# A change to a kernel

A Trainium2 kernel in raw Bass. Each change is traced through the code before it is run; then its result is given, and at the end why.

## The inputs

From the reference program:

~~~python
kernel_name = 'mk_gnn_ffn_d4_gnn_r32_4fab12'
~~~

The reference program's inputs, by name, type and shape:

~~~text
x: float32 [3125, 256]
src: int32 [50000]
dst: int32 [50000]
edge_weight: float32 [50000]
L0_gnn_W: float32 [4, 256, 64]
L0_gnn_att: float32 [4, 128]
L0_ffn_gate_w: float32 [256, 8]
L0_ffn_gate_b: float32 [8]
L0_ffn_W1: float32 [8, 256, 512]
L0_ffn_b1: float32 [8, 512]
L0_ffn_W2: float32 [8, 512, 256]
L0_ffn_b2: float32 [8, 256]
L1_gnn_W_u: float32 [8, 256]
L1_gnn_b_u: float32 [8]
L1_gnn_W_v: float32 [8, 256]
L1_ffn_attention_mask: float32 [8, 1, 1, 128]
L1_ffn_wr: float32 [256, 1]
L1_ffn_br: float32 [1]
L1_ffn_w1: float32 [256, 1024]
L1_ffn_b1: float32 [1024]
L1_ffn_w2: float32 [1024, 256]
L1_ffn_b2: float32 [256]
L2_gnn_fc_w: float32 [3, 256, 256]
L2_gnn_fc_b: float32 [3, 256]
L2_gnn_ch_w: float32 [3, 4, 64, 64]
L2_gnn_ch_b: float32 [3, 4, 64]
L2_gnn_mlp_w: float32 [256, 768]
L2_gnn_mlp_b: float32 [256]
L2_ffn_W_gat: float32 [256, 16]
L2_ffn_att_src: float32 [4, 4]
L2_ffn_att_dst: float32 [4, 4]
L2_ffn_b_gat: float32 [16]
L2_ffn_ln_gamma: float32 [16]
L2_ffn_ln_beta: float32 [16]
L2_ffn_W1: float32 [4, 256, 512]
L2_ffn_b1: float32 [4, 512]
L2_ffn_W2: float32 [4, 512, 256]
L2_ffn_b2: float32 [4, 256]
L2_ffn_edge_index: int32 [2, 32768]
L3_gnn_W1l: float32 [256, 512]
L3_gnn_W1r: float32 [256, 512]
L3_gnn_a1: float32 [4, 128]
L3_gnn_b1: float32 [512]
L3_gnn_W2l: float32 [512, 256]
L3_gnn_W2r: float32 [512, 256]
L3_gnn_a2: float32 [1, 256]
L3_gnn_b2: float32 [256]
L3_ffn_Wg: float32 [8, 256]
L3_ffn_bg: float32 [8]
L3_ffn_W1: float32 [8, 1024, 256]
L3_ffn_b1: float32 [8, 1024]
L3_ffn_W2: float32 [8, 256, 1024]
L3_ffn_b2: float32 [8, 256]
~~~

## The kernel

This version passes the check below. Parts that the changes do not touch are left out, as marked.

~~~python
from contextlib import ExitStack, contextmanager
import numpy as np
import concourse.bass as bass
from concourse import mybir
F32 = mybir.dt.float32
BF16 = mybir.dt.bfloat16
F32R = mybir.dt.float32r
I32 = mybir.dt.int32
ALU = mybir.AluOpType
ACT = mybir.ActivationFunctionType
AX = mybir.AxisListType
P = 128
# ... lines 13 to 115 left out
def sort_edges(nc, C, g, dst_rows, dst_cols, src_cols, w_cols):
# ... lines 117 to 119 left out
    with ExitStack() as outer:
# ... lines 121 to 132 left out
        with phase(nc) as ph:
# ... lines 134 to 146 left out
            with nc.Block() as block:
# ... lines 148 to 207 left out
                def _(act):
# ... lines 209 to 211 left out
                    with act.Fori(0, TURNS) as i:
                        for s in range(2):
                            hold(act, counted[s], i + 2, act_passed)
                            act.activation(counts[:, bass.ds(i * (2 * SUB) + s * SUB, SUB), :],
                                           psum[:, s, 0, 0:SUB * NT].rearrange("p (j l) -> p j l", j=SUB),
                                           ACT.Copy).then_inc(taken[s], 1)
# ... lines 218 to 458 left out
class Pass:
    def __init__(self, graph, source, target, feats, cols, heads, slope, score, inner, mask, dead=None,
# ... lines 461 to 463 left out
        self.target = target
        self.feats = feats
        self.cols = cols
        self.heads = heads
        self.slope = slope
        self.score = score
        self.inner = inner
        self.mask = mask
        self.target_ends = target_ends
        self.dead = dead
    def per_head(self, ap):
        if self.inner == "h":
            return ap.rearrange("p a (f h) -> p a f h", h=self.heads)
        return ap.rearrange("p a (h f) -> p a h f", h=self.heads)
    def spread(self, ap):
        each = self.feats // self.heads
        return wide(ap, 2, each) if self.inner == "h" else wide(ap, 3, each)
def weight_rows(nc, C, e, run_rows, last_state):
    g, F, K, R = e.graph, e.feats, SLOTS, e.graph.R
    RING, WR, SR = 12, 4, 6
    with phase(nc) as ph:
        G = ph.sb("G", [P, RING, K, F])
        weighed = ph.sb("weighed", [P, WR, K, F])
        state = ph.sb("state", [P, SR, F])
        psum = ph.ps("psum", [P, WR, 512])
        gathered, stored = ph.sem_ring("gathered", RING), ph.sem_ring("stored", SR)
        weighed_made, summed, state_made = ph.sem("weighed_made"), ph.sem("summed"), ph.sem("state_made")
        with nc.Block() as block:
            @block.gpsimd
            def _(pool):
                for r in range(R):
                    if r >= RING:
                        pool.wait_ge(weighed_made, r - RING + 1)
                    for k in range(K):
                        pool.indirect_dma_start(
                            out=G[:, r % RING, k, :], out_offset=None, in_=e.source,
                            in_offset=bass.IndirectOffsetOnAxis(ap=g.src[:, r * K + k:r * K + k + 1], axis=0)
                        ).then_inc(gathered[r % RING], 16)
            @block.scalar
            def _(act):
                for r in range(R):
                    act.wait_ge(gathered[r % RING], 16 * K * (r // RING + 1))
                    if r >= WR:
                        act.wait_ge(summed, r - WR + 1)
                    for k in range(K):
                        last = act.activation(weighed[:, r % WR, k, :], G[:, r % RING, k, :], ACT.Copy,
                                              scale=g.weight[:, r, k:k + 1])
                    last.then_inc(weighed_made, 1)
            @block.tensor
            def _(pe):
                for r in range(R):
                    pe.wait_ge(weighed_made, r + 1)
                    if r >= WR:
                        pe.wait_ge(state_made, r - WR + 1)
                    for k in range(K):
                        last = pe.matmul(psum[:, r % WR, 0:F], C.ident[:], weighed[:, r % WR, k, :],
                                         start=(k == 0), stop=(k == K - 1))
                    last.then_inc(summed, 1)
            @block.vector
            def _(v):
                for r in range(R):
                    v.wait_ge(summed, r + 1)
                    if r >= SR:
                        v.wait_ge(stored[r % SR], 16 * (r // SR))
                    if r == 0:
                        v.tensor_copy(state[:, 0, :], psum[:, 0, 0:F]).then_inc(state_made, 1)
                    else:
                        v.scalar_tensor_tensor(state[:, r % SR, :], state[:, (r - 1) % SR, :], g.cont[:, r:r + 1],
                                               psum[:, r % WR, 0:F], ALU.mult, ALU.add).then_inc(state_made, 1)
                    v.drain()
                v.tensor_copy(last_state[:], state[:, (R - 1) % SR, :])
            @block.sync
            def _(sp):
                for r in range(R):
                    sp.wait_ge(state_made, r + 1)
                    sp.dma_start(run_rows[:, r, :], state[:, r % SR, :]).then_inc(stored[r % SR], 16)
                for s in range(SR):
                    sp.wait_ge(stored[s], 16 * ((R - s + SR - 1) // SR))
def sum_rows(nc, C, e, run_rows, last_state, top):
    g, F, H, K, R = e.graph, e.feats, e.heads, SLOTS, e.graph.R
# ... lines 544 to 549 stand in the diff
        state = ph.sb("state", [P, SR, W])
        at_end = ph.sb("at_end", [P, R, H])
        target = ph.sb("target", [P, R, H])
        last_target = ph.sb("last_target", [P, H])
        score_e = ph.sb("score_e", [P, CH, K, H])
        score_x = ph.sb("score_x", [P, 2, CH, K + 1, H])
        dead = ph.sb("dead", [P, CH, K, H])
        best = ph.sb("best", [P, CH, H])
        lowered = ph.sb("lowered", [P, R, K])
        psum = ph.ps("psum", [P, PB, 512])
        power_banks = ph.ps("power", [P, 3, 512])
        power = power_banks[:, :, 0:CH * (K + 1) * H].rearrange("p b (s k h) -> p b s k h", s=CH, k=K + 1)
        ends_in, last_in = ph.sem("ends_in"), ph.sem("last_in")
        gathered, stored = ph.sem_ring("gathered", RING), ph.sem_ring("stored", SR)
        scored, powered, weighed_made, summed, state_made = (ph.sem(n) for n in (
            "scored", "powered", "weighed_made", "summed", "state_made"))
        with nc.Block() as block:
            @block.gpsimd
            def _(pool):
                pool.indirect_dma_start(
                    out=last_target[:], out_offset=None, in_=e.target,
                    in_offset=bass.IndirectOffsetOnAxis(ap=g.last_node[:, 0:1], axis=0)).then_inc(last_in, 16)
                for r in range(R):
                    if r >= RING:
                        pool.wait_ge(weighed_made, r - RING + 1)
                    for k in range(K):
                        pool.indirect_dma_start(
                            out=G[:, r % RING, k, :], out_offset=None, in_=e.source,
                            in_offset=bass.IndirectOffsetOnAxis(ap=g.src[:, r * K + k:r * K + k + 1], axis=0)
                        ).then_inc(gathered[r % RING], 16)
            @block.scalar
            def _(act):
                for c, (s, n) in enumerate(chunks):
                    act.wait_ge(scored, c + 1)
                    if c * CH >= WR:
                        act.wait_ge(summed, s + n - WR)
                    at = s % WR
# ... lines 587 to 592 stand in the diff
                    pe.wait_ge(weighed_made, r + 1)
                    if r >= PB:
                        pe.wait_ge(state_made, r - PB + 1)
                    for k in range(K):
                        last = pe.matmul(psum[:, r % PB, 0:W], C.ident[:], weighed[:, r % WR, k, :],
                                         start=(k == 0), stop=(k == K - 1))
                    last.then_inc(summed, 1)
            @block.vector
            def _(v):
                v.tensor_scalar(lowered[:], e.mask[:], 1.0, MASKED, ALU.subtract, ALU.mult)
                v.memset(top[:, 0, :], -MASKED / 10)
                v.wait_ge(ends_in, 16)
                v.wait_ge(last_in, 16)
                v.tensor_copy(at_end[:, R - 1, :], last_target[:])
                v.drain()
                for h in range(H):
                    v.tensor_tensor_scan(target[:, R - 1::-1, h], g.cont[:, R:0:-1], at_end[:, R - 1::-1, h],
                                         0.0, ALU.mult, ALU.add)
                v.drain()
                def score(c, s, n):
                    q, now = c % 2, score_e[:, 0:n]
                    v.drain()
                    for r in range(s, s + n):
                        v.wait_ge(gathered[r % RING], 16 * K * (r // RING + 1))
                    v.tensor_tensor(now, G[:, s % RING:s % RING + n, :, F:W], wide(target[:, s:s + n, :], 2, K), ALU.add)
                    v.drain()
                    v.scalar_tensor_tensor(now, now, e.slope, now, ALU.mult, ALU.max)
                    v.drain()
                    if e.dead is not None:
                        v.tensor_scalar(dead[:, 0:n], now, 0.0, e.dead, ALU.is_equal, ALU.mult)
                        v.drain()
                        v.tensor_tensor(now, now, dead[:, 0:n], ALU.add)
                        v.drain()
                    v.tensor_tensor(now, now, wide(lowered[:, s:s + n, :], 3, H), ALU.add)
                    v.drain()
                    v.tensor_reduce(best[:, 0:n], now.rearrange("p s k h -> p s h k"), AX.X, ALU.max)
                    v.drain()
                    for r in range(s, s + n):
                        v.scalar_tensor_tensor(top[:, r + 1, :], top[:, r, :], g.apart[:, r:r + 1], best[:, r - s],
                                               ALU.add, ALU.max)
                        v.drain()
                    if c >= 2:
                        v.wait_ge(powered, c - 1)
                    for r in range(s, s + n):
                        v.scalar_tensor_tensor(score_x[:, q, r - s, K], top[:, r, :], g.apart[:, r:r + 1],
                                               top[:, r + 1, :], ALU.add, ALU.subtract)
                    v.tensor_tensor(score_x[:, q, 0:n, 0:K], now, wide(top[:, s + 1:s + n + 1, :], 2, K),
                                    ALU.subtract).then_inc(scored, 1)
                def weigh(c, s, n):
                    v.wait_ge(powered, c + 1)
                    for r in range(s, s + n):
# ... lines 644 to 649 stand in the diff
                            v.wait_ge(stored[r % SR], 16 * (r // SR))
                        if r:
                            v.tensor_tensor(e.per_head(to[:, 0:F].unsqueeze(1)), e.per_head(of[:, 0:F].unsqueeze(1)),
                                            e.spread(power[:, c % 3, r - s, K:K + 1]), ALU.mult)
                            v.tensor_tensor(to[:, F:W], of[:, F:W], power[:, c % 3, r - s, K], ALU.mult)
                            v.drain()
                            v.wait_ge(summed, r + 1)
                            v.tensor_tensor(to, to, psum[:, r % PB, 0:W], ALU.add).then_inc(state_made, 1)
                        else:
                            v.wait_ge(summed, 1)
                            v.tensor_copy(to, psum[:, 0, 0:W]).then_inc(state_made, 1)
                        v.drain()
# ... lines 662 to 668 stand in the diff
                v.tensor_copy(last_state[:], state[:, (R - 1) % SR, :])
            @block.sync
            def _(sp):
                sp.dma_start(at_end[:], e.target_ends.rearrange("(p r) h -> p r h", p=P)).then_inc(ends_in, 16)
                for r in range(R):
                    sp.wait_ge(state_made, r + 1)
                    sp.dma_start(run_rows[:, r, :], state[:, r % SR, :]).then_inc(stored[r % SR], 16)
                for s in range(SR):
                    sp.wait_ge(stored[s], 16 * ((R - s + SR - 1) // SR))
def att_rows(nc, C, e, att, run_rows, last_state, top):
    g, F, H, K = e.graph, e.feats, e.heads, SLOTS
    R, W = g.R, F + H
    RING = 6
    TURNS, REST = divmod(R, RING)
    with phase(nc) as ph:
        stage = ph.sb("stage", [P, RING, K * 4], I32)
        G = ph.sb("G", [P, RING, K + 1, W])
        T = ph.sb("T", [P, RING, W])
        weighed = ph.sb("weighed", [P, K + 1, F])
        score_e = ph.sb("score_e", [P, RING, K + 1, H])
        score_x = ph.sb("score_x", [P, RING, K + 1, H])
        best = ph.sb("best", [P, 1, H])
        prob = ph.sb("prob", [P, RING, K + 2, H])
        lowered = ph.sb("lowered", [P, R, K])
        idx_in, gathered, consumed = (ph.sem_ring(n, RING) for n in ("idx_in", "gathered", "consumed"))
        scored, powered = ph.sem_ring("scored", RING), ph.sem_ring("powered", RING)
        state_ready, state_out, state_free = (ph.sem_ring(n, RING) for n in (
            "state_ready", "state_out", "state_free"))
        flipped, bent, attended, seen = (ph.sem_ring(n, 2) for n in ("flipped", "bent", "attended", "seen"))
        sp_passed, pool_passed, v_passed, act_passed, pe_passed = (ph.sem(n) for n in (
            "sp_passed", "pool_passed", "v_passed", "act_passed", "pe_passed"))
        bent_sb = ph.sb("bent_sb", [P, 2, DC, K, P])
        ident_k = ph.sb("ident_k", [P, K, P])
        have_ident = ph.sem("have_ident")
        psum_t = ph.ps("psum_t", [P, 2, DC, K, P])
        psum_e = ph.ps("psum_e", [P, 2, 512])
        idx_view = g.records.rearrange("(p r k) c -> p r (k c)", p=P, k=K)
        per_turn = 16 * (K + 1)
        with nc.Block() as block:
            @block.sync
            def _(sp):
                for s in range(RING):
                    sp.dma_start(stage[:, s, :], idx_view[:, s, :]).then_inc(idx_in[s], 16)
                def store_state(i, s):
                    to = (s + 1) % RING
                    hold(sp, state_ready[to], i + 1, sp_passed)
                    sp.dma_start(run_rows[:, bass.ds(i * RING + s, 1), :].rearrange("p o f -> p (o f)"),
                                 G[:, to, K, :]).then_inc(state_out[to], 16)
                def state_stored(i, s):
                    to = (s + 1) % RING
                    hold(sp, state_out[to], i * 16 + 16, state_free[to])
                def next_indices(i, s):
                    hold(sp, gathered[s], i * per_turn + per_turn, sp_passed)
                    sp.dma_start(stage[:, s, :], idx_view[:, bass.ds(i * RING + (RING + s), 1), :]
                                 .rearrange("p o c -> p (o c)")).then_inc(idx_in[s], 16)
                with sp.Fori(0, TURNS - 1) as i:
                    for s in range(RING):
                        next_indices(i, s)
                        store_state(i, s)
                        if s:
                            state_stored(i, s - 1)
                    state_stored(i, RING - 1)
                for s in range(RING):
                    if s < REST:
                        next_indices(TURNS - 1, s)
                    store_state(TURNS - 1, s)
                    if s:
                        state_stored(TURNS - 1, s - 1)
                state_stored(TURNS - 1, RING - 1)
                for s in range(REST):
                    store_state(TURNS, s)
                    state_stored(TURNS, s)
            @block.gpsimd
            def _(pool):
                def gather(i, s):
                    hold(pool, idx_in[s], i * 16 + 16, pool_passed)
                    hold(pool, consumed[s], i + 1, pool_passed)
                    for k in range(K):
                        pool.indirect_dma_start(
                            out=G[:, s, k, :], out_offset=None, in_=e.source,
# ... lines 749 to 760 left out
            def _(pe):
                pe.wait_ge(have_ident, 1)
                def flip(i, s):
# ... lines 764 to 766 left out
                    for b in range(DC):
                        pe.matmul(psum_t[:, q, b].rearrange("p k n -> p (k n)"), T[:, s, b * P:(b + 1) * P],
                                  ident_k[:].rearrange("p k n -> p (k n)"), start=True, stop=False)
                        for k in range(K):
                            last = pe.matmul(psum_t[:, q, b, k, :], G[:, s, k, b * P:(b + 1) * P], C.ident[:],
# ... lines 772 to 797 left out
            def _(act):
# ... lines 799 to 804 left out
                def power(i, s, n):
                    hold(act, scored[s], i + 1, act_passed)
                    act.activation(prob[:, s:s + n, 1:K + 2], score_x[:, s:s + n], ACT.Exp).then_inc(powered[s], 1)
# ... lines 808 to 818 left out
            def _(v):
# ... lines 820 to 822 left out
                v.memset(G[:, 0, K, :], 0.0)
# ... lines 824 to 830 left out
                def score(i, s, n):
# ... lines 832 to 837 left out
                    v.tensor_tensor(now, G[:, s:s + n, 0:K, F:W], wide(to, 2, K), ALU.add)
# ... lines 839 to 859 left out
                def weigh(i, s):
                    r, to = bass.ds(i * RING + s, 1), (s + 1) % RING
                    hold(v, powered[s], i + 1, v_passed)
                    v.tensor_tensor(prob[:, s, 0], prob[:, s, K + 1], G[:, s, K, F:W], ALU.mult)
                    v.tensor_tensor(e.per_head(weighed[:]), e.per_head(G[:, s, :, 0:F]),
# ... lines 865 to 867 left out
                    v.tensor_reduce(G[:, to, K, F:W], prob[:, s, 0:K + 1].rearrange("p k h -> p h k"), AX.X,
                                    ALU.add)
                    v.tensor_reduce(G[:, to, K, 0:F], weighed[:].rearrange("p k f -> p f k"), AX.X,
# ... lines 871 to 882 left out
                v.tensor_copy(last_state[:], G[:, R % RING, K, :])
def edge_pass(nc, C, e, att, finish):
    g, F, H, K = e.graph, e.feats, e.heads, SLOTS
    R = g.R
    soft = e.score != "weight"
    W = F + (H if soft else 0)
# ... lines 889 to 892 left out
    with ExitStack() as outer:
# ... lines 894 to 904 left out
        with phase(nc) as ph:
# ... lines 906 to 921 left out
            spread, topped, spread2, shifted, powered, carried = (ph.sem(n) for n in (
                "spread", "topped", "spread2", "shifted", "powered", "carried"))
            last_top = top[:, R, :]
            with nc.Block() as block:
# ... lines 926 to 932 left out
                def _(pe):
                    if soft:
# ... lines 935 to 943 left out
                        pe.wait_ge(powered, 1)
                        for h in range(H):
                            if e.inner == "h":
# ... lines 947 to 964 left out
                def _(act):
                    if soft:
                        act.wait_ge(shifted, 1)
                        act.activation(masked[:], masked[:], ACT.Exp, scale=-1.0)
                        act.activation(factor[:], factor[:], ACT.Exp).then_inc(powered, 1)
                @block.vector
                def _(v):
# ... lines 972 to 975 left out
                    if soft:
# ... lines 977 to 993 left out
                        v.wait_ge(powered, 1)
# ... lines 995 to 1000 left out
                    for i in range(NG):
# ... lines 1002 to 1005 left out
                        mine = got[:, i * GRP:(i + 1) * GRP, :]
                        v.wait_ge(added, i + 1)
                        v.wait_ge(landed[i], 16 * GRP)
                        if soft:
                            v.tensor_scalar(den[:], psum_n[:, :, W:WC], 1.0, None, ALU.add)
                            v.drain()
                            v.tensor_tensor(e.per_head(mine[:, :, 0:F]), e.per_head(mine[:, :, 0:F]), e.spread(den[:]),
                                            ALU.mult)
                            v.tensor_tensor(mine[:, :, F:W], mine[:, :, F:W], den[:], ALU.mult)
                            v.drain()
                        v.tensor_tensor(mine, mine, psum_n[:, :, 0:W], ALU.add).then_inc(read, 1)
                        v.drain()
                        if soft:
                            v.tensor_scalar(den2[:], mine[:, :, F:W], 0.0, None, ALU.is_le)
                            v.drain()
                            v.tensor_tensor(den[:], mine[:, :, F:W], den2[:], ALU.add)
# ... lines 1022 to 1024 left out
                            v.tensor_tensor(e.per_head(mine[:, :, 0:F]), e.per_head(mine[:, :, 0:F]), e.spread(den2[:]),
                                            ALU.mult)
                            v.drain()
                        finish.vector(v, slice(i * GRP, (i + 1) * GRP), mine)
# ... lines 1029 to 1050 left out
class ToTable:
    def __init__(self, table, cols, bias=None, scale=None, raw=False):
        self.table, self.cols, self.bias, self.scale, self.raw = table, cols, bias, scale, raw
    def vector(self, v, tiles, got):
        out = got[:, :, 0:self.cols]
        if self.scale is not None:
            v.tensor_tensor(out, out, wide(self.scale[:, tiles], 2, self.cols), ALU.mult)
# ... lines 1058 to 1063 left out
def turn(nc, C, xT, table=None, cols=D, norm=True, keep_table=None, add=False, parts=None):
    KB = cols // P
    with phase(nc) as ph:
# ... lines 1067 to 1077 left out
        with nc.Block() as block:
# ... lines 1079 to 1132 left out
            def _(act):
# ... lines 1134 to 1136 left out
                with act.Fori(0, NG) as i:
                    for s in range(GRP):
                        hold(act, turned, i * GRP + (s + 1), act_passed)
                        for to in (xT,) if parts is None else (parts[0], xT):
                            last = act.activation(to[:, :, bass.ds(i * UNIT + s * P, P)],
                                                  psum[:, s, 0:cols].rearrange("p (b q) -> p b q", q=P), ACT.Copy)
                        last.then_inc(taken, 1)
def project(nc, C, xT, jobs, cols, K=D, extra=0, at_ends=None):
    KB, J = K // P, len(jobs)
    with phase(nc) as ph:
# ... lines 1147 to 1162 left out
        def spot(i, j):
            return slice((j % 2) * GRP, (j % 2 + 1) * GRP) if J > 1 else bass.ds(i * GRP, GRP)
        def one(i, j, s):
            return slice((j % 2) * GRP + s, (j % 2) * GRP + s + 1) if J > 1 else bass.ds(i * GRP + s, 1)
        with nc.Block() as block:
# ... lines 1168 to 1212 left out
            def _(act):
                with act.Fori(0, NG) as i:
                    for s in range(GRP):
                        hold(act, made, i * (J * GRP) + ((J - 1) * GRP + s + 1), act_passed)
                        act.activation(x[:, s], xT[:, :, bass.ds(i * UNIT + s * P, P)], ACT.Copy).then_inc(staged, 1)
# ... lines 1218 to 1255 left out
    before = scratch
# ... lines 1257 to 1267 left out
def choose_experts(nc, C, logits, gates, E, K, among_chosen):
    with phase(nc) as ph:
# ... lines 1270 to 1274 left out
        shifted, powered = ph.sem("shifted"), ph.sem("powered")
        with nc.Block() as block:
            @block.scalar
            def _(act):
                act.wait_ge(shifted, 1)
                act.activation(prob[:], prob[:], ACT.Exp).then_inc(powered, 1)
            @block.vector
            def _(v):
# ... lines 1283 to 1287 left out
                v.wait_ge(powered, 1)
# ... lines 1289 to 1325 left out
def experts(nc, C, parts, gates, E, H, func, w1, b1, w2, b2):
    HC = H // P
    with phase(nc) as ph:
# ... lines 1329 to 1353 left out
        with nc.Block() as block:
# ... lines 1355 to 1383 left out
            def _(pe):
# ... lines 1385 to 1391 left out
                def expert(e):
                    hold(pe, w1_split, e + 2, pe_passed)
                    with pe.Fori(0, NG) as c:
                        u = e * NG + c
                        for m in range(HC):
                            s = m % 2
                            hold(pe, h_taken[s], u * H2 + (m // 2 + 1), pe_passed)
                            for half in range(2):
                                nodes = bass.ds(c * UNIT + half * HALF, HALF)
                                for k in range(DC):
                                    block_of = slice(m * P, (m + 1) * P)
# ... lines 1403 to 1410 left out
                        def second(t, m):
                            tile = slice(t * P, (t + 1) * P)
# ... lines 1413 to 1476 left out
def channel_mix(nc, C, xT, fc_w, fc_b, ch_w, scale, table):
    with phase(nc) as ph:
# ... lines 1479 to 1491 left out
        with nc.Block() as block:
# ... lines 1493 to 1533 left out
            def _(v):
# ... lines 1535 to 1537 left out
                with v.Fori(0, NG) as i:
# ... lines 1539 to 1541 left out
                    v.tensor_tensor(rows[:], flat, wide(scale[:, bass.ds(i * GRP, GRP)], 2, D), ALU.mult)
                    v.drain()
                    v.sem_inc(ready, 1)
def add_product(nc, C, xT, weight, bias=None):
    with phase(nc) as ph:
# ... lines 1547 to 1554 left out
        with nc.Block() as block:
# ... lines 1556 to 1573 left out
            def _(act):
                with act.Fori(0, NG) as i:
                    for s in range(GRP):
                        hold(act, made, i * GRP + (s + 1), act_passed)
                        act.activation(x[:, s], xT[:, :, bass.ds(i * UNIT + s * P, P)], ACT.Copy).then_inc(staged, 1)
# ... lines 1579 to 1633 left out
def score_experts(nc, C, table, b_gat, gamma, beta, logits):
    F, E = 16, 4
# ... lines 1636 to 1680 left out
def build(nc, a, out, layers=8):
    class C:
        pass
    with ExitStack() as ctx:
# ... lines 1685 to 1766 left out
        for step in range(3):
# ... lines 1768 to 1772 left out
            with rows((P, D)) as (bias,):
                load_rows(nc, [(bias[:], a["L2_gnn_ch_b"][step:step + 1, :].broadcast_to([P, D]))])
                edge_pass(nc, C, Pass(main, mixed, None, D, D, 1, None, "weight", "f", None), None,
                          ToTable(conv, D, bias=bias, scale=main.norm_in))
# ... lines 1777 to 1912 left out
~~~

## The check

Each version is built for the chip and then run in the instruction-level simulator with its race detector on. The run must end, and the outputs must be finite and agree with the reference within bounds. A version can fail by a data race, a semaphore race, a deadlock, NaN or inf, wrong values, a read of memory that it has not written, or a refusal by the build. The simulator fills memory that was never written with NaN and refuses most reads of bytes that still belong to an earlier tile. The race detector takes semaphore waits and drains, with what follows from them, as order. Queue order serves between TensorE's matmuls and transposes, except in the row-tile case below; on another engine it does not order a compute instruction's write after an earlier compute instruction's read, whatever the distance. It also counts as data races, when nothing orders them, two engines on one PSUM bank and 32-partition quadrant, reads included; two matmuls from different row tiles of one tiling mode into one bank and quadrant; and two Pool instructions in which different Q7 cores both read or both write the same 16 partitions, the cores being counted from each operand's start partition. A wait on an engine's compute instruction covers its earlier compute instructions. Most reads of SBUF or PSUM bytes last written under another tensor's name are refused, padding included.

## Change 1, to the kernel above

~~~diff
--- before.py
+++ after.py
@@ -544,6 +544,7 @@
     W = F + H
     RING, CH, WR, SR, PB = 12, 3, 9, 6, 5
     chunks = [(s, min(CH, R - s)) for s in range(0, R, CH)]
+    by_head = e.inner == "f"
     with phase(nc) as ph:
         G = ph.sb("G", [P, RING, K, W])
         weighed = ph.sb("weighed", [P, WR, K, W])
@@ -587,6 +588,15 @@
                     act.activation(power[:, c % 3, 0:n], score_x[:, c % 2, 0:n], ACT.Exp)
                     act.activation(weighed[:, at:at + n, :, F:W], score_x[:, c % 2, 0:n, 0:K, :],
                                    ACT.Exp).then_inc(powered, 1)
+                    if by_head:
+                        act.drain()
+                        for r in range(s, s + n):
+                            for k in range(K):
+                                for h in range(H):
+                                    mine = slice(h * (F // H), (h + 1) * (F // H))
+                                    last = act.activation(weighed[:, r % WR, k, mine], G[:, r % RING, k, mine], ACT.Copy,
+                                                          scale=weighed[:, r % WR, k, F + h:F + h + 1])
+                            last.then_inc(weighed_made, 1)
             @block.tensor
             def _(pe):
                 for r in range(R):
@@ -644,6 +654,7 @@
                         v.tensor_tensor(e.per_head(weighed[:, r % WR, :, 0:F]), e.per_head(G[:, r % RING, :, 0:F]),
                                         e.spread(power[:, c % 3, r - s, 0:K]), ALU.mult).then_inc(weighed_made, 1)
                 def carry_on(c, s, n):
+                    v.wait_ge(powered, c + 1)
                     for r in range(s, s + n):
                         to, of = state[:, r % SR], state[:, (r - 1) % SR]
                         if r >= SR:
@@ -662,7 +673,7 @@
                 for c in range(len(chunks) + 2):
                     if c < len(chunks):
                         score(c, *chunks[c])
-                    if 0 <= c - 1 < len(chunks):
+                    if 0 <= c - 1 < len(chunks) and not by_head:
                         weigh(c - 1, *chunks[c - 1])
                     if c >= 2:
                         carry_on(c - 2, *chunks[c - 2])
~~~

### Trace

1. The diff hunk by hunk.
 - Hunk 1 adds `by_head = e.inner == "f"` in `sum_rows`, beside `RING, CH, WR, SR, PB = 12, 3, 9, 6, 5`. No buffer is touched.
 - Hunk 2 adds, on the scalar queue after the `powered` increment, `act.drain()` and per-row, per-slot, per-head Copies. They read `G` and `weighed[..., F + h]`, write `weighed[..., 0:F]`, and increment `weighed_made` once a row.
 - Hunk 3 adds `v.wait_ge(powered, c + 1)` at the head of `carry_on`.
 - Hunk 4 skips `weigh` on the vector engine when `by_head` holds, so its wait on `powered` and its `weighed_made` increments go with it.

2. Does the head slice match the layout? For `inner` equal to "f", `per_head` is `"p a (h f) -> p a h f"`, so head h occupies columns h*(F/H) to (h+1)*(F/H)-1. The new `mine` is that same range. The old factor was `power[:, c % 3, r - s, 0:K]`. The new one is `weighed[:, r % WR, k, F + h]`. Both are `ACT.Exp` of `score_x[:, c % 2, r - s, k, h]`: the second Exp writes `weighed[:, at:at + n, :, F:W]` with `at = s % WR`. With CH = 3 and WR = 9, `at` is 0, 3 or 6, so slot `at + (r - s)` equals `r % 9`. The values agree. For another `inner`, `weigh` still runs and only one engine increments `weighed_made` in either build.

3. Are the operands legal? The scale is a [P, 1] SBUF operand, a form the Trainium skill's ScalarE page allows, and `weight_rows` passes one of the same shape, `g.weight[:, r, k:k + 1]`. Input and output are [P, F/H] in SBUF. The scale column is at or beyond F and the output is below F, so no instruction overwrites its own scale. Copy adds no bias, so the product is the same multiply. No allocation changes, so no space question arises.

4. Read after write on the scalar engine: `weighed[..., F:W]` is written by the Exp and read as `scale` by the next Copies. The Trainium skill's VectorE page warns that program order does not make this safe, a ScalarE `scale` operand included. The line between them is `act.drain()`, which the check counts as order. Each Copy afterwards reads only columns from F and writes only columns below F, so no further drain is owed inside the loop.

5. Who fills `G` before the scalar engine reads it? There is no `gathered` wait on the scalar queue. Chunk 0: the vector `score` waits `gathered[0..2]` at 16K each, then issues the subtract with `then_inc(scored, 1)`. The scalar queue waits `scored` at 1. Chunk 4, rows 12 to 14: the vector waits `gathered[0..2]` at 32K, then `scored` reaches 5, which is what the scalar queue waits for. Chain DMA, vector, scalar: ordered on every chunk, the shorter last one included, since both sides run over `range(s, s + n)`.

6. Can the pool refill `G` too early? Row 12 waits `weighed_made` at 1. That increment sits on `last`, the final Copy of row 0; a wait on it covers the earlier Copies of that row. The vector's reads of `G[..., F:W]` in `score` came before `scored` at 1, which the scalar queue had waited on. So both readers precede the refill. The same chain orders the later increments of `gathered[0]` after the vector's wait at 16K, so no semaphore count is met by mixed gathers.

7. Reuse of `weighed`. Rows 0 to 8 use fresh slots. At c = 3, s = 9, n = 3, the scalar queue waits `summed` at 9+3-9 = 3, so rows 0 to 2 have been multiplied. That covers the tensor engine's reads. What about the scalar engine's own earlier reads of the scale column in slot 0, which the Exp of chunk 3 overwrites? Queue order would not serve there. The tensor engine, however, waited `weighed_made` at r + 1 before each row, and those increments follow the Copies that read the scales. Scalar, tensor, scalar is a full chain, and it holds for c = 4 with `summed` at 6. A last chunk with n = 1 waits s+1-9, exactly the row it replaces.

8. Does the tensor engine see complete rows? `pe.wait_ge(weighed_made, r + 1)` is met by row r's last Copy. Earlier scalar work, including the Exp that writes F:W, is covered by it. The count rises once per row, as before: `last.then_inc` stands outside the k loop and inside the r loop.

9. The removed wait. `weigh(c - 1)` held `v.wait_ge(powered, c)` before `carry_on(c - 2)`, which reads `power[:, (c - 2) % 3]`. The new line in `carry_on` gives `powered` at (c-2)+1 = c-1, exactly the chunk read. In `score`, `score_x[:, q]` is still guarded by `powered` at c - 1. The scratch `score_e` and `best` are protected by the `v.drain()` that opens `score`, so the loss of `weigh` between two iterations leaves nothing open there.

10. Banks of `power`. Chunk c + 3 rewrites bank c % 3. The vector issues `carry_on(c)` in iteration c + 2 and `score(c + 3)` in iteration c + 3; the scalar write waits `scored` at c + 4. So the read precedes it. For chunk 3: `carry_on(0)` runs in iteration 2, `scored` reaches 4 in iteration 3. While the vector reads bank (c-2) % 3 in iteration c, the scalar engine can be no further than chunk c, banks (c-1) % 3 and c % 3. The three banks differ, so no bank collision. `psum` takes 5 banks with `state_made` at r - 4, untouched.

11. Can the longer scalar queue close a cycle? In iteration c the vector's `score(c)` needs row 3c+2 gathered, hence `weighed_made` at 3c-9, the end of chunk c-4. The scalar queue finishes that after `scored` c-3 and `summed` 3c-18, both earlier. With c = 4 that is `weighed_made` at 3, chunk 0, which needs only `scored` at 1. Then `carry_on(c - 2)` needs `summed` up to 3c-3: the scalar queue needs `scored` c-1 and `summed` 3c-12; the tensor engine for row 3c-4 needs `state_made` 3c-8, while `carry_on(c - 3)` has made 3c-6. All lie behind. Tail: the last two iterations run only `carry_on`, with every chunk scored, so the scalar queue drains.

12. Numbers on the way: every scale is an Exp that was already computed, and `G` is read with the same rows as before. No unwritten byte enters: row slots below 9 get F:W from the Exp and 0:F from the H slices, which cover F whole provided H divides F, as `rearrange` already required.

13. Weighing: nothing found stays open. The riskiest new access is the scale read of the freshly written `weighed[..., F + h]`, closed by `act.drain()`; next is its overwrite three chunks later, closed by `act.wait_ge(summed, s + n - WR)` through the tensor engine. The forecast is a pass, with the residual doubt in unseen builder details.

Verdict before the run: it passes the check (chance of passing: 91 in 100).

### Result

The version passed the check. It also gave the right result on a Trainium2 chip.

## Why change 1 passed

A near version failed with a data race:

~~~text
PsumBankConflict: PSUM bank conflict (core 0): DVE READ(power_9) and the earlier Activation WRITE(power_9) both use PSUM bank 5, partitions 0-31, and nothing orders them: the earlier instruction is Activation instruction #2031 and engine DVE is only synchronized with Activation instructions through #2030.
Prior Instruction I-5463 : ACT Activation wait:S[summed_9]>=111 out=[dt.float32@power_9_set:[[1536, 128], [1, 60]]] in=[dt.float32@score_x_9_set+60:[[120, 128], [1, 60]], 0, 1, 0] func=ActivationFunctionType.Exp 
[cut]
~~~

From that version to this one:

~~~diff
--- before.py
+++ after.py
@@ -655,4 +655,5 @@
                                         e.spread(power[:, c % 3, r - s, 0:K]), ALU.mult).then_inc(weighed_made, 1)
                 def carry_on(c, s, n):
+                    v.wait_ge(powered, c + 1)
                     for r in range(s, s + n):
                         to, of = state[:, r % SR], state[:, (r - 1) % SR]
~~~

The change most easily breaks where `weigh` leaves the vector queue, because `weigh(c - 1)` took `v.wait_ge(powered, c + 1)` with it, ahead of `carry_on(c - 2)`, which reads `power[:, c % 3, ...]`. The new first line of `carry_on`, `v.wait_ge(powered, c + 1)`, restores that order.

The near version lacks only this line. While scoring lasts, `score(c)` waits for `powered` at c - 1, which is just what `carry_on(c - 2)` needs. The last two iterations have no `score`.

The message fits that gap. The ACT write waits for `summed` at 111, so s + n = 120 with full chunks: s = 117, chunk 39. 39 % 3 is 0, the first `power` bank, bank 5 if the five `psum` banks come first. DVE is synchronised through #2030, likely the last Copy of chunk 38, by way of `summed` at 117. The unnamed DVE read is likely the first multiply of `carry_on(39)`, which stands before `v.wait_ge(summed, r + 1)`. That `carry_on(38)` raised nothing suggests 41 chunks.

The rule comes from the stated check and the message: two engines on one bank and quadrant need order, and a write must be ordered before its read. In the kernel before the change `weigh`'s wait gave it. `act.drain()` similarly orders the new scale reads; its removal is not run.

The trace in hindsight. The forecast was right. Step 9 decided it: it listed the wait that left with `weigh` and matched the new one to chunk c - 2 at `powered` c - 1. Its counts hold on recount, as do those of steps 5, 6, 7, 10 and 11.



Step 9 did not say that `score` already covers the steady trips, so that the line matters only in the tail; step 11 noted that tail but only for deadlock. Step 13 ranked the scale read as riskiest, while the shown failure lies at `carry_on`. No step rested on left-out lines; step 12's division of F by H is a stated condition. The run settles the residual doubt about builder details for this build.

To carry over. When work moves to another engine, list the waits in the removed block that later code relied on, and test their replacements in the last loop trips, where a neighbouring stage that waits on the same semaphore no longer runs.
